# A change to a kernel

A Trainium2 kernel in Tile. Each change is traced through the code before it is run; then its result is given, and at the end why.

## The inputs

From the reference program:

~~~python
kernel_name = 'mk_gnn_ffn_d2_gnn_r8_2711c7'
~~~

The reference program's inputs, by name, type and shape:

~~~text
x: float32 [12500, 256]
src: int32 [212500]
dst: int32 [212500]
L0_gnn_W: float32 [256, 256]
L0_gnn_att_src: float32 [4, 64]
L0_gnn_att_dst: float32 [4, 64]
L0_gnn_bias: float32 [256]
L0_ffn_Wr: float32 [256, 8]
L0_ffn_br: float32 [8]
L0_ffn_W1: float32 [8, 256, 256]
L0_ffn_b1: float32 [8, 256]
L0_ffn_g1: float32 [8, 256]
L0_ffn_be1: float32 [8, 256]
L0_ffn_m1: float32 [8, 256]
L0_ffn_v1: float32 [8, 256]
L0_ffn_W2: float32 [8, 256, 256]
L0_ffn_b2: float32 [8, 256]
L0_ffn_g2: float32 [8, 256]
L0_ffn_be2: float32 [8, 256]
L0_ffn_m2: float32 [8, 256]
L0_ffn_v2: float32 [8, 256]
L0_ffn_Wo: float32 [8, 256, 256]
L0_ffn_bo: float32 [8, 256]
L1_gnn_W: float32 [256, 256]
L1_gnn_att_src: float32 [8, 32]
L1_gnn_att_dst: float32 [8, 32]
L1_gnn_bias: float32 [256]
L1_gnn_gamma: float32 [256]
L1_gnn_beta: float32 [256]
L1_ffn_W_gat: float32 [256, 16]
L1_ffn_att_src: float32 [4, 4]
L1_ffn_att_dst: float32 [4, 4]
L1_ffn_b_gat: float32 [16]
L1_ffn_ln_gamma: float32 [16]
L1_ffn_ln_beta: float32 [16]
L1_ffn_W1: float32 [4, 256, 512]
L1_ffn_b1: float32 [4, 512]
L1_ffn_W2: float32 [4, 512, 256]
L1_ffn_b2: float32 [4, 256]
L1_ffn_edge_index: int32 [2, 131072]
~~~

## The kernel

This version passes the check below. Parts that the changes do not touch are left out, as marked.

~~~python
from contextlib import ExitStack
import concourse.bass as bass
import concourse.tile as tile
from concourse import mybir
from concourse.bass import ds
F32 = mybir.dt.float32
F32R = mybir.dt.float32r
BF16 = mybir.dt.bfloat16
I32 = mybir.dt.int32
AF = mybir.ActivationFunctionType
ALU = mybir.AluOpType
AX = mybir.AxisListType
PSUM = bass.MemoryType.PSUM
DRAM = bass.MemoryType.DRAM
N = 12500
D = 256
P = 128
NT = 125
NTILE = N // NT
NPAIR = NTILE // 2
E0 = 212500
R0, C0 = 125, 1700
EG = 131072
RG, CG = 128, 1024
T0 = 18
TG = 17
NTG = 66
NTH = 104
FP = 64
BP = 2560
# ... lines 31 to 33 left out
def window(ap, dims):
    return bass.AP(ap.tensor, ap.offset, dims, runtime_checks=ap.runtime_checks)
class Graph:
    def __init__(self, H, W, T, E, blk, nblk):
        self.H, self.W, self.T, self.E = H, W, T, E
        self.C = W // H
        self.ROW = W + 2 * H
        self.blk, self.nblk = blk, nblk
        self.eps_den = None
# ... lines 43 to 45 left out
def _build(ctx, tc, nc, d, out, stop, force_slow):
    v, s, pe, gp, sy = nc.vector, nc.scalar, nc.tensor, nc.gpsimd, nc.sync
    s.preload_act_table_set("natural_log_exp_and_others")
    cp = ctx.enter_context(tc.tile_pool(name="const", bufs=1))
    dr = ctx.enter_context(tc.tile_pool(name="dram", bufs=1, space=DRAM))
    g0 = Graph(4, D, T0, E0, SB0, E0 // SB0)
    g1 = Graph(8, D, T0, E0, SB0, E0 // SB0)
    g2 = Graph(4, 16, TG, EG, SBG, EG // SBG)
    g0.tab = dr.tile([N, g0.ROW], F32, name="tab0")
    g1.tab = dr.tile([N, g1.ROW], F32, name="tab1")
    g2.tab = dr.tile([N, g2.ROW], F32, name="tab2")
    g0.srcp = g1.srcp = dr.tile([E0 + BP], I32, name="srcp0")
    g0.dlp = g1.dlp = dr.tile([FP + E0 + BP], BF16, name="dlp0")
    g2.srcp = dr.tile([EG + BP], I32, name="srcp2")
    g2.dlp = dr.tile([FP + EG + BP], BF16, name="dlp2")
# ... lines 61 to 63 left out
    g2.dsti = dst2
    x2d = dr.tile([N, D], F32, name="x2d")
    x3d = dr.tile([N, D], F32, name="x3d")
# ... lines 67 to 69 left out
    ident = cp.tile([P, P], F32, name="ident")
    anti = cp.tile([P, P], F32, name="anti")
    identb = cp.tile([P, P], BF16, name="identb")
# ... lines 73 to 75 left out
    gp.iota(iorow_i, pattern=[[1, P]], base=0, channel_multiplier=0)
    gp.iota(iocol_i, pattern=[[1, 1]], base=0, channel_multiplier=1)
# ... lines 78 to 101 left out
    def attw(pool, g, name, w, asrc, adst):
        H, W = g.H, g.W
        wc = pool.tile([P, 2, g.ROW], F32, name=f"wc{name}")
        sy.dma_start(wc[:, :, 0:W], w.rearrange("(k p) c -> p k c", p=P))
        with tc.tile_pool(name=f"attw{name}", bufs=1) as tp:
# ... lines 107 to 109 left out
            for k in range(2):
                for q in range(2):
                    pr = tp.tile([P, W], F32, name=f"pr{k}{q}")
# ... lines 113 to 117 left out
    def pads(g, pp):
        pi = pp.tile([P, BP // P], I32, name="pi")
        pb = pp.tile([P, FP], BF16, name="pb")
# ... lines 121 to 135 left out
    def row_starts(g, pp, pps, df, rows, cols, nt, name):
# ... lines 137 to 140 left out
        pr = pps.tile([P, 512], F32, name="mm")
# ... lines 142 to 156 left out
        pr2 = pps.tile([P, 512], F32, name="mm")
# ... lines 158 to 166 left out
        mx = pp.tile([1, 2], F32, name="mx")
# ... lines 168 to 175 left out
    with tc.tile_pool(name="pre0", bufs=1) as pp, tc.tile_pool(name="pre0p", bufs=1, space=PSUM) as pps:
# ... lines 177 to 203 left out
    g2.rpi = cp.tile([1, NTH], I32, name="rpi2")
    def sort_steps(pp, pps):
# ... lines 206 to 223 left out
        cur = [ka, kb]
# ... lines 225 to 236 left out
                pt = pps.tile([P, 512], F32, name="mm")
# ... lines 238 to 286 left out
    def rstd_of(sp, var, eps, name):
        sh = list(var.shape)
        vp = sp.tile(sh, F32, name=f"vp{name}")
        v.tensor_scalar(vp, var, eps, None, ALU.add)
        y = sp.tile(sh, F32, name=f"ry{name}")
        s.activation(y, vp, AF.Ln)
        s.activation(y, y, AF.Exp, scale=-0.5)
        t = sp.tile(sh, F32, name=f"rt{name}")
        if sh[1] == 1:
            v.scalar_tensor_tensor(t, y, vp, y, ALU.mult, ALU.mult)
        else:
            v.tensor_tensor(t, y, vp, ALU.mult)
            v.tensor_tensor(t, t, y, ALU.mult)
        v.tensor_scalar(t, t, -0.5, 1.5, ALU.mult, ALU.add)
        v.tensor_tensor(y, y, t, ALU.mult)
        return y
    def layernorm(sp, xt, name):
        n = xt.shape[0]
        st = sp.tile([n, 6], F32, name=f"bst{name}")
        v.bn_stats(st, xt)
        mv = sp.tile([n, 2], F32, name=f"bmv{name}")
        v.bn_aggr(mv, st)
        y = rstd_of(sp, mv[:, 1:2], 1e-5, name)
        xn = sp.tile([n, D], F32, name=f"xn{name}")
        v.tensor_scalar(xn, xt, mv[:, 0:1], y, ALU.subtract, ALU.mult)
        return xn
    def turned(pm, xn):
        pt = pm.tile([P, 2, NT], F32, name="mm")
        for k in range(2):
            pe.transpose(pt[:, k, :], xn[:, k * P : (k + 1) * P], ident[:NT, :NT])
        return pt
    def table(sp, pm, g, wc, xT, i):
        pt = pm.tile([P, 512], F32, name="mm")
        for k in range(2):
            pe.matmul(pt[:NT, : g.ROW], xT[:, k, :], wc[:, k, :], start=(k == 0), stop=(k == 1))
        row = sp.tile([NT, g.ROW], F32, name="row", bufs=1)
        s.copy(row, pt[:NT, : g.ROW])
        sy.dma_start(g.tab[ds(i * NT, NT), :], row)
    def load_own(sp, g, i, bufs=None, name="own"):
        own = sp.tile([NT, g.ROW], F32, name=name, bufs=bufs)
# ... lines 327 to 339 stand in the diff
            self.Q = [k.tile([P, 2, H, T], F32, name=f"Q{q}") for q in range(2)]
            self.z = [k.tile([P, 3 * H], F32, name=f"z{q}") for q in range(2)]
            self.fz = [k.tile([P, 3 * H], BF16, name=f"fz{q}") for q in range(2)]
            self.S = [k.tile([2 * H, P + 1], F32, name=f"S{q}") for q in range(2)]
            for q in range(2):
                v.memset(self.Q[q], NEG)
                v.memset(self.z[q], 0.0)
                v.memset(self.fz[q], 0.0)
                v.memset(self.S[q], NEG)
# ... lines 349 to 355 stand in the diff
            if self.next == len(self.chunks):
                return
            i, q = self.chunks[self.next]
            self.next += 1
            if q == 0:
                self.m[i] = self.pre(i)
            m, g = self.m[i], self.g
            H, T, W = g.H, g.T, g.W
            t0, n = self.cols[q]
            R = self.r.tile([P, self.ch, g.ROW], F32, name="R")
            for t in range(n):
                gp.indirect_dma_start(
                    out=R[:, t, :], out_offset=None, in_=g.tab[:, :],
                    in_offset=bass.IndirectOffsetOnAxis(ap=m["idx"][:, t0 + t : t0 + t + 1], axis=0))
            asc = m["asc"]
            s.copy(asc[:, 0, :, t0 : t0 + n], R[:, 0:n, W : W + H].rearrange("p t h -> p h t"))
# ... lines 372 to 377 stand in the diff
            par = i % 2
            m = dict(i=i, R=[])
            idx = w.tile([P, T + 1], I32, name="idx", bufs=3)
            v.tensor_copy(idx[0:1, T : T + 1], g.rpi[0:1, i : i + 1])
            st = sy.value_load(idx[0:1, T : T + 1], min_val=0, max_val=g.E)
            sy.dma_start(idx[:, 0:T], g.srcp[ds(st, P * T)].rearrange("(p t) -> p t", t=T))
            dlw = w.tile([P, T + 2], BF16, name="dlw")
# ... lines 385 to 391 stand in the diff
            v.tensor_copy(prs[:, 0, :], a)
            v.tensor_tensor(r1, a, prs[:, 0, :], ALU.subtract)
            v.tensor_copy(prs[:, 1, :], r1)
            v.tensor_tensor(prs[:, 2, :], r1, prs[:, 1, :], ALU.subtract)
            oht = drow.rearrange("p (e t) -> p e t", t=T)
            v.tensor_scalar(oht, oht, iocol[:NT, par : par + 1], None, ALU.is_equal)
            aos = w.tile([P, 2, H, T], F32, name="aos")
            if self.wide:
                ao = self.pm.tile([P, 512], F32, name="mm")
                ao = ao[:, : T * 6 * H].rearrange("p (t q a) -> p t q a", t=T, q=3)
                for t in range(T):
                    pe.matmul(ao[:, t], oht[:, :, t], prs, start=True, stop=True)
                av = [ao[:, :, q, :].rearrange("p t (a h) -> p a h t", a=2) for q in range(3)]
                s.copy(aos, av[0])
                for q in (1, 2):
                    for a2 in range(2):
                        v.tensor_tensor(aos[:, a2], aos[:, a2], av[q][:, a2], ALU.add)
            else:
                ao = self.pm.tile([P, 512], F32, name="mm")
                ao = ao[:, : T * 2 * H].rearrange("p (t a) -> p t a", t=T)
                for t in range(T):
                    for q in range(3):
                        pe.matmul(ao[:, t, :], oht[:, :, t], prs[:, q, :], start=(q == 0), stop=(q == 2))
                s.copy(aos, ao.rearrange("p t (a h) -> p a h t", a=2))
            nb = w.tile([P, T + 1], F32, name="nb")
            v.tensor_tensor(nb, dlw[:, 1 : T + 2], dlw[:, 0 : T + 1], ALU.not_equal)
            v.tensor_scalar(nb, nb, NEG, None, ALU.mult)
            nbm = w.tile([P, T], F32, name="nbm")
            v.tensor_scalar(nbm, nb[:, 0:T], -1.0, NEG, ALU.mult, ALU.add)
            Q, fz = self.Q[par], self.fz[par]
            v.tensor_copy(Q[:, 0, :, 1:T], nb[:, 1:T].unsqueeze(1).to_broadcast([P, H, T - 1]))
            v.tensor_copy(Q[:, 1, :, 1:T], nb[:, T - 1 : 0 : -1].unsqueeze(1).to_broadcast([P, H, T - 1]))
            fm = w.tile([P, 2, T], F32, name="fm")
            v.tensor_tensor_scan(fm[:, 0, :], nb[:, 0:T], zeros[:, :T], 0.0, ALU.add, ALU.min)
            v.tensor_tensor_scan(fm[:, 1, :], nb[:, T:0:-1], zeros[:, :T], 0.0, ALU.add, ALU.min)
            ib = w.tile([P, 1], F32, name="ib")
            v.tensor_reduce(ib, nb[:, 1:T], AX.X, ALU.min)
            v.tensor_tensor(
                fz.rearrange("p (a h) -> p a h", h=H)[:, 0:3:2, :],
                nb[:, 0 : T + 1 : T].unsqueeze(2).to_broadcast([P, 2, H]),
                ib.unsqueeze(2).to_broadcast([P, 2, H]), ALU.add)
            pc = self.pc.tile([P, 2 * P + 2 * H], F32, name="pc")
            pe.matmul(pc[: 2 * H, 0:P], fz[:, 0 : 2 * H], identb, start=True, stop=False)
            pe.matmul(pc[: 2 * H, 0:P], fz[:, H : 3 * H], antib, start=False, stop=True)
            fs = w.tile([2 * H, P], BF16, name="fs")
            s.copy(fs, pc[: 2 * H, 0:P])
            es = w.tile([P, H, T], F32, name="es")
            v.tensor_tensor(es, aos[:, 0], aos[:, 1], ALU.add)
# ... lines 440 to 446 stand in the diff
            H, T, W, ROW = g.H, g.T, g.W, g.ROW
            par = m["i"] % 2
            Q, z, S = self.Q[par], self.z[par], self.S[par]
            aos, fm, fs, pc, es, asc = (m[k] for k in ("aos", "fm", "fs", "pc", "es", "asc"))
            v.tensor_copy(asc[:, 1], asc[:, 0, :, ::-1])
            sc = w.tile([P, 2, H, T], F32, name="sc")
            v.tensor_tensor_scan(
                sc.rearrange("p a h t -> p (a h t)"), Q.rearrange("p a h t -> p (a h t)"),
                asc.rearrange("p a h t -> p (a h t)"), NEG, ALU.add, ALU.max)
            v.tensor_copy(z.rearrange("p (a h) -> p a h", h=H)[:, 0:3:2, :], sc[:, :, :, T - 1])
            pe.matmul(pc[: 2 * H, P : 2 * P], z[:, 0 : 2 * H], ident, start=True, stop=False)
            pe.matmul(pc[: 2 * H, P : 2 * P], z[:, H : 3 * H], anti, start=False, stop=True)
            v.tensor_tensor_scan(S[:, 1 : P + 1], fs, pc[: 2 * H, P : 2 * P], NEG, ALU.add, ALU.max)
            srv = w.tile([2 * H, P], F32, name="srv")
            s.copy(srv, S[:, P - 1 :: -1])
# ... lines 462 to 468 stand in the diff
            v.tensor_tensor(sc, sc, e2, ALU.max)
            seg = w.tile([P, H, T], F32, name="seg")
            v.tensor_tensor(seg, sc[:, 0], sc[:, 1, :, ::-1], ALU.max)
            v.tensor_tensor(seg, seg, aos[:, 0], ALU.max)
            v.tensor_tensor(seg, seg, aos[:, 1], ALU.add)
            v.scalar_tensor_tensor(seg, seg, 0.2, seg, ALU.mult, ALU.max)
            v.tensor_tensor(e2[:, 0], asc[:, 0], aos[:, 1], ALU.add)
# ... lines 476 to 499 stand in the diff
                for t in range(n):
                    pe.matmul(U[:NT], oh[:, t, :], R[:, t, :], start=(t0 + t == 0), stop=(t0 + t == T - 1))
                self.gather()
                yield
            return U[:NT], m["own"]
    class SlowPools:
        def __init__(self, c):
            self.w = c.enter_context(tc.tile_pool(name="sw", bufs=1))
            self.p = c.enter_context(tc.tile_pool(name="sp", bufs=1, space=PSUM))
            k = c.enter_context(tc.tile_pool(name="sk", bufs=1))
            self.base = k.tile([P, 1], F32, name="base")
    def slow_ranges(g, c, name):
        k = c.enter_context(tc.tile_pool(name="srk", bufs=1))
        rng = k.tile([1, 2 * NTH], I32, name=f"rng{name}")
        nb, blk = g.nblk, g.blk
        rows = R0 if g is not g2 else RG
        per = nb // rows
        with tc.tile_pool(name="sr", bufs=1) as pp, tc.tile_pool(name="srp", bufs=1, space=PSUM) as pps:
            di = pp.tile([rows, per, blk], I32, name="di")
# ... lines 519 to 521 left out
            for q, op in enumerate((ALU.max, ALU.min)):
                bm = pp.tile([rows, per], F32, name=f"bm{q}")
                v.tensor_reduce(bm, df, AX.X, op)
                sy.dma_start(bmm[q, 0:nb].rearrange("(p a) -> p a", a=per), bm)
            b1 = pp.tile([NTH, nb], F32, name="b1")
            b2 = pp.tile([NTH, nb], F32, name="b2")
# ... lines 528 to 544 left out
            for q in range(2):
                pr = pps.tile([1, NTH], F32, name="pr")
# ... lines 547 to 549 left out
    def agg_slow(sl, g, i, rng, own):
        H, W, ROW, C, B = g.H, g.W, g.ROW, g.C, g.blk
# ... lines 552 to 556 left out
        acc = w.tile([NT, ROW], F32, name="acc")
        v.memset(acc, 0.0)
        def block(e):
# ... lines 560 to 563 left out
            R = w.tile([B, ROW], F32, name="sR")
# ... lines 565 to 570 left out
            oh = w.tile([B, NT], F32, name="soh")
            v.tensor_scalar(oh, iorow[:B, :NT], rel, None, ALU.is_equal)
            return R, oh
        with tc.For_i(lo, hi, 1) as e:
            R, oh = block(e)
            ohm = w.tile([B, NT], F32, name="ohm")
            v.tensor_scalar(ohm, oh, -NEG, NEG, ALU.mult, ALU.add)
            for h in range(H):
                X = w.tile([B, NT], F32, name="X")
# ... lines 580 to 582 left out
                mx = w.tile([NT, 1], F32, name="smx")
# ... lines 584 to 591 left out
        es = w.tile([NT, H], F32, name="es")
# ... lines 593 to 596 left out
        with tc.For_i(lo, hi, 1) as e:
            R, oh = block(e)
            pt = sl.p.tile([NT, B], F32, name="px")
            pe.transpose(pt, oh, ident[:B, :B])
            ohT = w.tile([NT, B], F32, name="ohT")
            v.tensor_copy(ohT, pt)
            pa = sl.p.tile([B, 2 * H], F32, name="pa")
            pe.matmul(pa, ohT, adm, start=True, stop=True)
            ee = w.tile([B, H], F32, name="ee")
            v.tensor_tensor(ee, R[:, W : W + H], pa[:, 0:H], ALU.add)
            v.scalar_tensor_tensor(ee, ee, 0.2, ee, ALU.mult, ALU.max)
            v.tensor_tensor(ee, ee, pa[:, H : 2 * H], ALU.subtract)
            v.tensor_scalar(ee, ee, 0.0, None, ALU.min)
            s.activation(R[:, W : W + H], ee, AF.Exp)
            Rh = R[:, 0:W].rearrange("p (h c) -> p h c", h=H)
            v.tensor_tensor(Rh, Rh, R[:, W : W + H].unsqueeze(2).to_broadcast([B, H, C]), ALU.mult)
            pu = sl.p.tile([NT, W + H], F32, name="spu")
            pe.matmul(pu, oh, R[:, 0 : W + H], start=True, stop=True)
            v.tensor_tensor(acc[:, 0 : W + H], acc[:, 0 : W + H], pu, ALU.add)
        return acc
    def normalised(sp, g, U, own, y=None):
        H, W, ROW, C = g.H, g.W, g.ROW, g.C
        dw = sp.tile([NT, 2 * H], F32, name="dw")
        s.copy(dw, U[:, W:ROW])
        ws = sp.tile([NT, H], F32, name="ws")
# ... lines 622 to 629 stand in the diff
        yv = y.rearrange("p (h c) -> p h c", h=H)
        v.tensor_tensor(yv, own[:, 0:W].rearrange("p (h c) -> p h c", h=H), ws.unsqueeze(2).to_broadcast([NT, H, C]), ALU.mult)
        v.tensor_tensor(y, y, U[:, 0:W], ALU.add)
        v.tensor_tensor(yv, yv, tot.unsqueeze(2).to_broadcast([NT, H, C]), ALU.mult)
        return y
    def split(eng, hi, lo, x):
        s.copy(hi, x)
        eng.tensor_tensor(lo, x, hi, ALU.subtract)
    def mm3(ps, wh, wl, xh, xl, first, last):
        pe.matmul(ps, wh, xh, start=first, stop=False)
        pe.matmul(ps, wh, xl, start=False, stop=False)
        pe.matmul(ps, wl, xh, start=False, stop=last)
    E8 = 8
    wA = ctx.enter_context(ExitStack())
    wp = wA.enter_context(tc.tile_pool(name="wp", bufs=1))
    WF = []
    for n in ("W1", "W2", "Wo"):
        WF.append((wp.tile([P, E8, 2, D], F32R, name=f"{n}h"), wp.tile([P, E8, 2, D], F32R, name=f"{n}l")))
    Wrh = wp.tile([P, 2, E8], F32R, name="Wrh")
    Wrl = wp.tile([P, 2, E8], F32R, name="Wrl")
    bo = wp.tile([E8, D], F32, name="bo")
    sy.dma_start(bo, d["L0_ffn_bo"])
    bias0 = bcast(wp, "bias0", d["L0_gnn_bias"], D)
# ... lines 653 to 655 left out
    with ExitStack() as c0:
        k0 = c0.enter_context(tc.tile_pool(name="k0", bufs=1))
        sp = c0.enter_context(tc.tile_pool(name="p0", bufs=2))
        pm = c0.enter_context(tc.tile_pool(name="p0p", bufs=2, space=PSUM))
        pw = c0.enter_context(tc.tile_pool(name="p0w", bufs=1, space=PSUM))
        wc0 = attw(k0, g0, "0", d["L0_gnn_W"], d["L0_gnn_att_src"], d["L0_gnn_att_dst"])
        def ffn0_weights():
            wr = k0.tile([P, 2, E8], F32, name="wr")
            sy.dma_start(wr, d["L0_ffn_Wr"].rearrange("(k p) e -> p k e", p=P))
            split(v, Wrh, Wrl, wr)
            for l in "12":
# ... lines 667 to 679 left out
                sb = wp.tile([P, 16], F32, name=f"shift{l}")
# ... lines 681 to 683 left out
            for l, n in enumerate(("W1", "W2", "Wo")):
                wf = k0.tile([P, E8, 2, D], F32, name="wf")
                sy.dma_start(wf, d[f"L0_ffn_{n}"].rearrange("e (k p) c -> p e k c", p=P))
                if l < 2:
                    sb = k0.tile([P, E8, D], F32, name="sbb")
# ... lines 689 to 695 left out
        GR = 4
        work = ffn0_weights()
        for q in range(NTILE // GR):
            x4 = sp.tile([NT, GR, D], F32, name="x4")
            sy.dma_start(x4, d["x"][ds(q * GR * NT, GR * NT), :].rearrange("(a p) c -> p a c", p=NT))
            st = sp.tile([NT, GR, 6], F32, name="st4")
            mv = sp.tile([NT, GR, 2], F32, name="mv4")
# ... lines 703 to 717 left out
                    pt = pm.tile([P, 512], F32, name="pr")
# ... lines 719 to 726 left out
        for _ in work:
            pass
    def softmax8(sp, lg):
        mx = sp.tile([NT, 1], F32, name="gmx")
        v.tensor_reduce(mx, lg, AX.X, ALU.max)
        v.tensor_scalar(mx, mx, -1.0, None, ALU.mult)
        ex = sp.tile([NT, E8], F32, name="gex", bufs=4)
        sm = sp.tile([NT, 1], F32, name="gsm")
        s.activation(ex, lg, AF.Exp, bias=mx, accum_out=sm)
# ... lines 736 to 738 left out
    def phase1_edges(sp, pm, pr, agg):
        xh = sp.tile([P, 2, 2 * NT], F32R, name="xh")
        xl = sp.tile([P, 2, 2 * NT], F32R, name="xl")
        x1, gw = [], []
        for k in range(2):
            i = pr * 2 + k
            kk = slice(k * NT, (k + 1) * NT)
            xt = sp.tile([NT, D], F32, name="xt")
            sy.dma_start(xt, d["x"][ds(i * NT, NT), :])
            U, own = yield from agg(i)
# ... lines 749 to 756 left out
            pg = pm.tile([P, 512], F32, name="mm")
# ... lines 758 to 763 left out
            pw = pm.tile([P, 512], F32, name="mm")
            pe.transpose(pw[:E8, :NT], w, ident[:NT, :NT])
            wT = sp.tile([E8, NT], F32, name="wT")
            s.copy(wT, pw[:E8, :NT])
            pb = pm.tile([P, 512], F32, name="mm")
# ... lines 769 to 772 left out
    def phase1_experts(sp, pm, xh, xl, x1, gw):
        def hidden(e, l, hh, hl):
            wh, wl = WF[l]
            ps = pm.tile([P, 2, 2 * NT], F32, name="mm")
            hf = sp.tile([P, 2, 2 * NT], F32, name="hf")
            for j in range(2):
                jj = slice(j * P, (j + 1) * P)
                for c in range(2):
                    mm3(ps[:, j], wh[:, e, c, jj], wl[:, e, c, jj], hh[:, c, :], hl[:, c, :], c == 0, c == 1)
                s.activation(hf[:, j], ps[:, j], AF.Relu, bias=shifts[l][:, 2 * e + j : 2 * e + j + 1])
            nh = sp.tile([P, 2, 2 * NT], F32R, name="hh", bufs=4)
            nl = sp.tile([P, 2, 2 * NT], F32R, name="hl", bufs=4)
            split(v, nh, nl, hf)
            return nh, nl
        def outer(e, hh, hl):
            wh, wl = WF[2]
            for k in range(2):
                kk = slice(k * NT, (k + 1) * NT)
                po = pm.tile([P, 512], F32, name="mm")
                for c in range(2):
                    mm3(po[:NT, :D], hh[:, c, kk], hl[:, c, kk], wh[:, e, c, :], wl[:, e, c, :], c == 0, c == 1)
                v.scalar_tensor_tensor(x1[k], po[:NT, :D], gw[k][:, e : e + 1], x1[k], ALU.mult, ALU.add)
        h1, h2 = {}, {}
        for e in range(E8 + 2):
            if e < E8:
                h1[e] = hidden(e, 0, xh, xl)
            if 1 <= e <= E8:
                h2[e - 1] = hidden(e - 1, 1, *h1.pop(e - 1))
            if e >= 2:
                outer(e - 2, *h2.pop(e - 2))
            yield
    def phase1_rows(sp, pm, pr, x1):
        for k in range(2):
            i = pr * 2 + k
            sy.dma_start(x2d[ds(i * NT, NT), :], x1[k])
            xn = layernorm(sp, x1[k], "a")
            xTk = sp.tile([P, 2, NT], F32, name="xTk", bufs=1)
            s.copy(xTk, turned(pm, xn))
            yield
            table(sp, pm, g1, wc1, xTk, i)
            yield
    def done(gen):
        while True:
            try:
                next(gen)
            except StopIteration as e:
                return e.value
    def woven(*gens):
        todo = sorted((lo + (hi - lo) * (q + 1) / n, j) for j, (g, n, lo, hi) in enumerate(gens) for q in range(n))
        for _, j in todo:
            next(gens[j][0], None)
        return [done(g[0]) for g in gens]
    def stepped(sl, g, rng):
        def f(i):
            own = load_own(sl.w, g, i)
            u = agg_slow(sl, g, i, rng, own)
            v.tensor_scalar(sl.base, sl.base, float(NT), None, ALU.add)
            return u, own
            yield
        return f
    fl0 = nc.values_load(flag0[0:1, 0:1], min_val=0, max_val=1)
    with tc.If(fl0 > 0) as cmp:
        with ExitStack() as c:
            sp = c.enter_context(tc.tile_pool(name="s1", bufs=2))
            pm = c.enter_context(tc.tile_pool(name="pm1", bufs=2, space=PSUM))
            pf = c.enter_context(tc.tile_pool(name="pf1", bufs=3, space=PSUM))
            ed = Edges(c, pm, g0, NTILE, 3, 10, True, 1)
            state = {}
            none = iter(())
            for pr in range(NPAIR + 2):
                ed_ = phase1_edges(sp, pm, pr, ed.sums) if pr < NPAIR else none
                ex = phase1_experts(sp, pf, *state[pr - 1]) if 1 <= pr <= NPAIR else none
                ro = phase1_rows(sp, pm, pr - 2, state.pop(pr - 2)[2]) if pr >= 2 else none
                state[pr] = woven((ed_, 18, 0.0, 0.9), (ex, 10, 0.0, 1.0), (ro, 4, 0.0, 0.4))[0]
    with cmp.Else():
        with ExitStack() as c:
            rng = slow_ranges(g0, c, "0")
            sl = SlowPools(c)
            sp = c.enter_context(tc.tile_pool(name="s1", bufs=2))
            pm = c.enter_context(tc.tile_pool(name="pm1", bufs=3, space=PSUM))
            v.memset(sl.base, 0.0)
            with tc.For_i(0, NPAIR, 1) as pr:
                st = done(phase1_edges(sp, pm, pr, stepped(sl, g0, rng)))
# ... lines 856 to 858 left out
    def dump(xd):
        with tc.tile_pool(name="dbg", bufs=2) as sp:
# ... lines 861 to 866 left out
    E4 = 4
    w1 = ctx.enter_context(tc.tile_pool(name="w1", bufs=1))
    V1 = [w1.tile([P, E4, 2, 512], F32R, name=f"V1{q}") for q in "hl"]
    V2 = [w1.tile([P, E4, 4, D], F32R, name=f"V2{q}") for q in "hl"]
    b2 = w1.tile([E4, D], F32, name="b2")
    b1 = w1.tile([P, 16], F32, name="b1")
    lt = w1.tile([NT, E4, E4], F32, name="lt")
    bgat = bcast(w1, "bgat", d["L1_ffn_b_gat"], 16)
    lng = bcast(w1, "lng", d["L1_ffn_ln_gamma"], 16)
    lnb = bcast(w1, "lnb", d["L1_ffn_ln_beta"], 16)
# ... lines 877 to 880 left out
        pt = pps.tile([P, 512], F32, name="mm")
# ... lines 882 to 900 left out
    def phase2_tile(sp, pm, k, i, half, pair, agg):
        xt = sp.tile([NT, D], F32, name="xt")
        sy.dma_start(xt, x2d[ds(i * NT, NT), :])
        U, own = done(agg(i))
        y = normalised(sp, g1, U, own)
        v.tensor_tensor(y, y, k["bias"], ALU.add)
# ... lines 907 to 919 left out
    with tc.If(fl0 > 0) as cmp:
        with ExitStack() as c:
# ... lines 922 to 924 left out
            pm = c.enter_context(tc.tile_pool(name="pm2", bufs=4, space=PSUM))
            ed = Edges(c, pm, g1, NTILE, 3, 14, False)
            sorting = sort_steps(pp, pm)
            weights = ffn1_weights(pp, pm)
            for i in range(NTILE):
                phase2_tile(sp, pm, kk, i, i % 2, i // 2, ed.sums)
                for _ in range(2):
                    next(sorting, None)
                if i % 6 == 3:
                    next(weights, None)
            for _ in sorting:
                pass
            for _ in weights:
                pass
    with cmp.Else():
        with ExitStack() as c:
            with tc.tile_pool(name="t2", bufs=1) as pp, tc.tile_pool(name="pm2", bufs=3, space=PSUM) as pm:
                for _ in sort_steps(pp, pm):
                    pass
                for _ in ffn1_weights(pp, pm):
                    pass
            rng = slow_ranges(g1, c, "1")
            sl = SlowPools(c)
            kk = phase2_constants(c.enter_context(tc.tile_pool(name="k2", bufs=1)))
            sp = c.enter_context(tc.tile_pool(name="s2", bufs=2))
            pm = c.enter_context(tc.tile_pool(name="pm2", bufs=3, space=PSUM))
            v.memset(sl.base, 0.0)
            with tc.For_i(0, NPAIR, 1) as pr:
                for h in range(2):
                    phase2_tile(sp, pm, kk, pr * 2 + h, h, pr, stepped(sl, g1, rng))
# ... lines 955 to 1031 stand in the diff
                    for c in range(2):
                        mm3(ps[:, j2], V1[0][:, e, c, jj], V1[1][:, e, c, jj], xh[:, c, :], xl[:, c, :], c == 0, c == 1)
# ... lines 1034 to 1067 stand in the diff
            sl = SlowPools(c)
            sp = c.enter_context(tc.tile_pool(name="s3", bufs=2))
# ... lines 1070 to 1076 stand in the diff
    "L0_ffn_g2", "L0_ffn_be2", "L0_ffn_m2", "L0_ffn_v2", "L0_ffn_Wo", "L0_ffn_bo", "L1_gnn_W", "L1_gnn_att_src",
    "L1_gnn_att_dst", "L1_gnn_bias", "L1_gnn_gamma", "L1_gnn_beta", "L1_ffn_W_gat", "L1_ffn_att_src",
    "L1_ffn_att_dst", "L1_ffn_b_gat", "L1_ffn_ln_gamma", "L1_ffn_ln_beta", "L1_ffn_W1", "L1_ffn_b1", "L1_ffn_W2",
    "L1_ffn_b2", "L1_ffn_edge_index",
]
def kernel(**inputs):
    import numpy as np
    import concourse.bacc as bacc
    from concourse.bass_utils import run_bass_kernel_spmd
    nc = bacc.Bacc("TRN2", target_bir_lowering=False, num_devices=1)
    arrays, d = {}, {}
    for name in _INS:
        a = np.ascontiguousarray(inputs[name])
        arrays[f"in_{name}"] = a
        d[name] = nc.dram_tensor(f"in_{name}", a.shape, mybir.dt.from_np(a.dtype), kind="ExternalInput").ap()
    out = nc.dram_tensor("out", (N, D), F32, kind="ExternalOutput").ap()
# ... lines 1093 to 1096 left out
~~~

## The check

Each version is built for the chip and then run in the instruction-level simulator with its race detector on. The run must end, and the outputs must be finite and agree with the reference within bounds. A version can fail by a data race, a semaphore race, a deadlock, NaN or inf, wrong values, a read of memory that it has not written, or a refusal by the build. The simulator fills memory that was never written with NaN and refuses most reads of bytes that still belong to an earlier tile. Tile gives a tile its slot at its first write; tiles of one tag take their slots in the order in which the code first writes them, while other ready work may be reordered; a deadlock over slots is found when the kernel is built.

## Change 1, to the kernel above

~~~diff
--- before.py
+++ after.py
@@ -327,13 +327,13 @@
         sy.dma_start(own, g.tab[ds(i * NT, NT), :])
         return own
     class Edges:
-        def __init__(self, c, pm, g, nt, ch, ring, wide, pu=2):
+        def __init__(self, c, pm, g, nt, ch, ring, wide, pu=2, group=0, tail=0):
             self.g, self.nt, self.ch, self.wide = g, nt, ch, wide
             self.w = c.enter_context(tc.tile_pool(name="fw", bufs=2))
             self.r = c.enter_context(tc.tile_pool(name="fr", bufs=ring))
-            self.pm = pm
+            self.pm, self.group, self.tail = pm, group, tail
             self.pc = c.enter_context(tc.tile_pool(name="fpc", bufs=1, space=PSUM))
-            self.pu = c.enter_context(tc.tile_pool(name="fpu", bufs=pu, space=PSUM))
+            self.pu = c.enter_context(tc.tile_pool(name="fpu", bufs=pu, space=PSUM)) if pu else None
             self.ph = c.enter_context(tc.tile_pool(name="fph", bufs=1, space=PSUM))
             k = c.enter_context(tc.tile_pool(name="fk", bufs=1))
             H, T = g.H, g.T
@@ -349,7 +349,7 @@
             self.cols = [(t, min(ch, T - t)) for t in range(0, T, ch)]
             self.chunks = [(i, q) for i in range(nt) for q in range(len(self.cols))]
             self.next = 0
-            self.m = {}
+            self.m, self.X, self.og_of = {}, {}, {}
             for _ in range(ring):
                 self.gather()
         def gather(self):
@@ -372,6 +372,17 @@
             m["R"].append(R)
             if t0 + n == T:
                 self.chain(m)
+        def own(self, i):
+            if not self.group:
+                return load_own(self.w, self.g, i, 3)
+            q, j = divmod(i, self.group)
+            if j == 0:
+                n = min(self.group, self.nt - i)
+                self.og = self.og_of[q] = self.w.tile([NT, self.group, self.g.ROW], F32, name="own", bufs=5)
+                sy.dma_start(
+                    self.og[:, 0:n],
+                    self.g.tab[ds(i * NT, n * NT), :].rearrange("(a p) c -> p a c", p=NT))
+            return self.og[:, j]
         def pre(self, i):
             g, w = self.g, self.w
             H, T, W, ROW = g.H, g.T, g.W, g.ROW
@@ -385,7 +396,7 @@
             sy.dma_start(dlw, window(g.dlp[ds(st + (FP - 1), P * T + 2)], [[T, P], [1, T + 2]]))
             drow = w.tile([NT, P * T], BF16, name="drow")
             sy.dma_start(drow, g.dlp[ds(st + FP, P * T)].partition_broadcast(NT))
-            own = load_own(w, g, i, 3)
+            own = m["own"] = self.own(i)
             a = own[:, W:ROW]
             prs = w.tile([NT, 3, 2 * H], BF16, name="prs")
             r1 = w.tile([NT, 2 * H], F32, name="r1")
@@ -440,7 +451,7 @@
             v.scalar_tensor_tensor(es, es, 0.2, es, ALU.mult, ALU.max)
             v.tensor_tensor(es, es, nbm.unsqueeze(1).to_broadcast([P, H, T]), ALU.add)
             asc = w.tile([P, 2, H, T], F32, name="asc")
-            m.update(idx=idx, own=own, oht=oht, aos=aos, fm=fm, fs=fs, pc=pc, es=es, asc=asc)
+            m.update(idx=idx, oht=oht, aos=aos, fm=fm, fs=fs, pc=pc, es=es, asc=asc)
             return m
         def chain(self, m):
             g, w = self.g, self.w
@@ -462,7 +473,13 @@
             pc2 = pc[:, 2 * P :]
             pe.matmul(pc2[:, 0:H], S[:, 0:P], ident[: 2 * H, 0:H], start=True, stop=True)
             pe.matmul(pc2[:, H : 2 * H], srv, ident[: 2 * H, H : 2 * H], start=True, stop=True)
-            e2 = w.tile([P, 2, H, T], F32, name="e2")
+            if self.group:
+                q, j = divmod(m["i"], self.group)
+                if j == 0:
+                    self.X[q] = self.window(q)
+                e2 = self.X[q][1][:, j]
+            else:
+                e2 = w.tile([P, 2, H, T], F32, name="e2")
             v.tensor_tensor(
                 e2, fm.unsqueeze(2).to_broadcast([P, 2, H, T]),
                 pc2.rearrange("p (a h) -> p a h", a=2).unsqueeze(3).to_broadcast([P, 2, H, T]), ALU.add)
@@ -476,24 +493,40 @@
             v.scalar_tensor_tensor(e2[:, 0], e2[:, 0], 0.2, e2[:, 0], ALU.mult, ALU.max)
             v.tensor_tensor(e2[:, 0], e2[:, 0], seg, ALU.subtract)
             v.tensor_tensor(e2[:, 1], es, seg, ALU.subtract)
+            if self.group:
+                return
             e2v = e2.rearrange("p a h t -> p (a h) t")
             for (t0, n), R in zip(self.cols, m["R"]):
                 s.activation(R[:, 0:n, W:ROW].rearrange("p t a -> p a t"), e2v[:, :, t0 : t0 + n], AF.Exp)
-        def sums(self, i):
-            if i >= self.nt:
-                return None, load_own(self.w, self.g, i, 2, "own_alone")
+        def window(self, q):
+            H, T = self.g.H, self.g.T
+            n = self.group * 2 * H * T
+            x = self.w.tile([P, n + self.tail], F32, name="X", bufs=5)
+            gp.memset(x[:, n:], 0.0)
+            if (q + 1) * self.group > self.nt:
+                v.memset(x[:, 0:n], 0.0)
+            return x, x[:, 0:n].rearrange("p (j a h t) -> p j a h t", j=self.group, a=2, h=H), x[:NT, n:]
+        def sums(self, i, U=None):
             g, w, m = self.g, self.w, self.m.pop(i)
-            H, T, W, C = g.H, g.T, g.W, g.C
+            H, T, W, ROW, C = g.H, g.T, g.W, g.ROW, g.C
             ohs = []
             for t0, n in self.cols:
-                po = self.ph.tile([P, 8, P], BF16, name="po")
-                for t in range(n):
-                    pe.transpose(po[:, t, :NT], m["oht"][:, :, t0 + t], identb[:NT, :NT])
                 oh = w.tile([P, self.ch, NT], F32, name="oh", bufs=4)
-                s.copy(oh[:, 0:n, :], po[:, 0:n, :NT])
+                for b in range(0, n, 8):
+                    nb = min(8, n - b)
+                    po = self.ph.tile([P, 8, P], BF16, name="po")
+                    for t in range(nb):
+                        pe.transpose(po[:, t, :NT], m["oht"][:, :, t0 + b + t], identb[:NT, :NT])
+                    s.copy(oh[:, b : b + nb, :], po[:, 0:nb, :NT])
                 ohs.append(oh)
+            if self.group:
+                q, j = divmod(i, self.group)
+                X = self.X[q][1][:, j].rearrange("p a h t -> p t (a h)")
+                for (t0, n), R in zip(self.cols, m["R"]):
+                    gp.tensor_copy(R[:, 0:n, W:ROW], X[:, t0 : t0 + n])
             yield
-            U = self.pu.tile([P, g.ROW], F32, name="U")
+            if U is None:
+                U = self.pu.tile([P, g.ROW], F32, name="U")
             for (t0, n), R, oh in zip(self.cols, m["R"], ohs):
                 Rh = R[:, 0:n, 0:W].rearrange("p t (h c) -> p t h c", h=H)
                 v.tensor_tensor(Rh, Rh, R[:, 0:n, W : W + H].unsqueeze(3).to_broadcast([P, n, H, C]), ALU.mult)
@@ -622,8 +655,6 @@
         v.scalar_tensor_tensor(ws, dw[:, 0:H], 0.0, dw[:, H : 2 * H], ALU.is_equal, ALU.add)
         tot = sp.tile([NT, H], F32, name="tot")
         v.tensor_tensor(tot, dw[:, 0:H], ws, ALU.add)
-        if g.eps_den:
-            v.tensor_scalar(tot, tot, g.eps_den, None, ALU.add)
         v.reciprocal(tot, tot)
         if y is None:
             y = sp.tile([NT, W], F32, name=f"y{W}", bufs=1)
@@ -955,77 +986,96 @@
     if stop == "p2":
         return dump(x3d)
     g2.eps_den = 1e-16
-    def gates(sp, g, U, own):
-        if U is None:
-            y = sp.tile([NT, 16], F32, name="y16", bufs=1)
-            v.tensor_scalar(y, own[:, 0:16], 1.0 / (1.0 + g.eps_den), None, ALU.mult)
-        else:
-            y = normalised(sp, g, U, own)
-        v.tensor_tensor(y, y, bgat, ALU.add)
-        st = sp.tile([NT, 6], F32, name="gst")
-        v.bn_stats(st, y)
-        mv = sp.tile([NT, 2], F32, name="gmv")
-        v.bn_aggr(mv, st)
-        r = rstd_of(sp, mv[:, 1:2], 1e-5, "g")
-        v.tensor_scalar(y, y, mv[:, 0:1], r, ALU.subtract, ALU.mult)
-        v.tensor_tensor(y, y, lng, ALU.mult)
-        v.tensor_tensor(y, y, lnb, ALU.add)
-        sco = sp.tile([NT, E4], F32, name="sco")
-        v.tensor_reduce(sco, y.rearrange("p (h e) -> p e h", h=4), AX.X, ALU.add)
+    def rsqrt(sp, x, name):
+        sh = list(x.shape)
+        b = sp.tile(sh, I32, name=f"qb{name}")
+        v.tensor_scalar(b, x.bitcast(I32), 1, None, ALU.logical_shift_right)
+        f = sp.tile(sh, F32, name=f"qf{name}")
+        v.tensor_scalar(f, b, -1.0, float(0x5F3759DF), ALU.mult, ALU.add)
+        v.tensor_copy(b, f)
+        y = b.bitcast(F32)
+        for q in range(4):
+            t = sp.tile(sh, F32, name=f"qt{name}")
+            v.tensor_tensor(t, y, x, ALU.mult)
+            v.tensor_tensor(t, t, y, ALU.mult)
+            v.tensor_scalar(t, t, -0.5, 1.5, ALU.mult, ALU.add)
+            z = sp.tile(sh, F32, name=f"qy{name}", bufs=2)
+            v.tensor_tensor(z, y, t, ALU.mult)
+            y = z
+        return y
+    def wide(t, n, m=16):
+        return t.unsqueeze(1).to_broadcast([NT, n, m])
+    def gate_scores(sp, y, n, name):
+        v.tensor_tensor(y, y, wide(bgat, n), ALU.add)
+        mu = sp.tile([NT, n], F32, name=f"mu{name}")
+        v.tensor_reduce(mu, y, AX.X, ALU.add)
+        v.tensor_scalar(mu, mu, 1.0 / 16, None, ALU.mult)
+        v.tensor_tensor(y, y, mu.unsqueeze(2).to_broadcast([NT, n, 16]), ALU.subtract)
+        sq = sp.tile([NT, n, 16], F32, name=f"sq{name}")
+        v.tensor_tensor(sq, y, y, ALU.mult)
+        var = sp.tile([NT, n], F32, name=f"var{name}")
+        v.tensor_reduce(var, sq, AX.X, ALU.add)
+        v.tensor_scalar(var, var, 1.0 / 16, 1e-5, ALU.mult, ALU.add)
+        r = rsqrt(sp, var, name)
+        v.tensor_tensor(y, y, r.unsqueeze(2).to_broadcast([NT, n, 16]), ALU.mult)
+        v.tensor_tensor(y, y, wide(lng, n), ALU.mult)
+        v.tensor_tensor(y, y, wide(lnb, n), ALU.add)
+        sco = sp.tile([NT, n, E4], F32, name=f"sco{name}")
+        v.tensor_reduce(sco, y.rearrange("p n (h e) -> p n e h", h=4), AX.X, ALU.add)
         v.tensor_scalar(sco, sco, 0.25, None, ALU.mult)
-        sa = sco.unsqueeze(2).to_broadcast([NT, E4, E4])
-        sb = sco.unsqueeze(1).to_broadcast([NT, E4, E4])
-        gt = sp.tile([NT, E4, E4], F32, name="gt")
-        eq = sp.tile([NT, E4, E4], F32, name="eq")
+        mx = sp.tile([NT, n], F32, name=f"gmx{name}")
+        v.tensor_reduce(mx, sco, AX.X, ALU.max)
+        return sco, mx.unsqueeze(2).to_broadcast([NT, n, E4])
+    def gate_weights(sp, sco, ex, w, name):
+        n = sco.shape[1]
+        gt = sp.tile([NT, n, E4, E4], F32, name=f"gt{name}")
+        eq = sp.tile([NT, n, E4, E4], F32, name=f"eq{name}")
+        sa = sco.unsqueeze(3).to_broadcast([NT, n, E4, E4])
+        sb = sco.unsqueeze(2).to_broadcast([NT, n, E4, E4])
         v.tensor_tensor(gt, sb, sa, ALU.is_gt)
         v.tensor_tensor(eq, sb, sa, ALU.is_equal)
-        v.tensor_tensor(eq, eq, lt, ALU.mult)
+        v.tensor_tensor(eq, eq, lt.unsqueeze(1).to_broadcast([NT, n, E4, E4]), ALU.mult)
         v.tensor_tensor(gt, gt, eq, ALU.add)
-        rk = sp.tile([NT, E4], F32, name="rk")
+        rk = sp.tile([NT, n, E4], F32, name=f"rk{name}")
         v.tensor_reduce(rk, gt, AX.X, ALU.add)
-        mx = sp.tile([NT, 1], F32, name="gmx")
-        v.tensor_reduce(mx, sco, AX.X, ALU.max)
-        v.tensor_scalar(mx, mx, -1.0, None, ALU.mult)
-        ex = sp.tile([NT, E4], F32, name="gex4")
-        s.activation(ex, sco, AF.Exp, bias=mx)
-        v.scalar_tensor_tensor(ex, rk, 1.5, ex, ALU.is_lt, ALU.mult)
-        sm = sp.tile([NT, 1], F32, name="gsm")
-        v.tensor_reduce(sm, ex, AX.X, ALU.add)
+        v.scalar_tensor_tensor(w, rk, 1.5, ex, ALU.is_lt, ALU.mult)
+        sm = sp.tile([NT, n], F32, name=f"gsm{name}")
+        v.tensor_reduce(sm, w, AX.X, ALU.add)
         v.reciprocal(sm, sm)
-        v.tensor_scalar(ex, ex, sm, None, ALU.mult)
-        return ex
-    def phase3_gates(sp, pm, pr, agg):
-        acc, gw = [], []
-        for k in range(2):
-            i = pr * 2 + k
-            xt = sp.tile([NT, D], F32, name="xt", bufs=6)
-            sy.dma_start(xt, x3d[ds(i * NT, NT), :])
-            U, own = done(agg(i))
-            w = gates(sp, g2, U, own)
-            wk = sp.tile([NT, E4], F32, name="wk", bufs=6)
-            v.tensor_copy(wk, w)
-            gw.append(wk)
-            pw = pm.tile([P, 512], F32, name="mm")
-            pe.transpose(pw[:E4, :NT], w, ident[:NT, :NT])
-            wT = sp.tile([E4, NT], F32, name="wT")
-            s.copy(wT, pw[:E4, :NT])
-            pb = pm.tile([P, 512], F32, name="mm")
-            pe.matmul(pb[:NT, :D], wT, b2, start=True, stop=True)
-            v.tensor_tensor(xt, xt, pb[:NT, :D], ALU.add)
-            acc.append(xt)
-        return acc, gw
-    def phase3_nodes(sp, pm, pr, acc, gw):
+        v.tensor_tensor(w, w, sm.unsqueeze(2).to_broadcast([NT, n, E4]), ALU.mult)
+    def attended(sp, g, U, own, n, name):
+        H, W, ROW, C = g.H, g.W, g.ROW, g.C
+        dw = sp.tile([NT, n, 2 * H], F32, name=f"dw{name}")
+        s.copy(dw, U[:, :, W:ROW])
+        ws = sp.tile([NT, n, H], F32, name=f"ws{name}")
+        v.scalar_tensor_tensor(ws, dw[:, :, 0:H], 0.0, dw[:, :, H : 2 * H], ALU.is_equal, ALU.add)
+        tot = sp.tile([NT, n, H], F32, name=f"tot{name}")
+        v.tensor_tensor(tot, dw[:, :, 0:H], ws, ALU.add)
+        v.tensor_scalar(tot, tot, g.eps_den, None, ALU.add)
+        v.reciprocal(tot, tot)
+        y = sp.tile([NT, n, W], F32, name=f"y{name}")
+        yv = y.rearrange("p n (h c) -> p n h c", h=H)
+        v.tensor_tensor(
+            yv, own[:, :, 0:W].rearrange("p n (h c) -> p n h c", h=H),
+            ws.unsqueeze(3).to_broadcast([NT, n, H, C]), ALU.mult)
+        v.tensor_tensor(y, y, U[:, :, 0:W], ALU.add)
+        v.tensor_tensor(yv, yv, tot.unsqueeze(3).to_broadcast([NT, n, H, C]), ALU.mult)
+        return y
+    def phase3_experts(sp, pf, pr, gw):
         xT = sp.tile([P, 2, 2 * NT], F32, name="xTp")
         sy.dma_start(xT, xt3d[ds(pr, 1)].rearrange("o p (c f) -> (o p) c f", c=2))
+        acc = sp.tile([NT, 2, D], F32, name="acc")
+        sy.dma_start(acc, x3d[ds(pr * 2 * NT, 2 * NT), :].rearrange("(a p) c -> p a c", p=NT))
         xh = sp.tile([P, 2, 2 * NT], F32R, name="xh")
         xl = sp.tile([P, 2, 2 * NT], F32R, name="xl")
         split(v, xh, xl, xT)
-        for e in range(E4):
+        yield
+        def hidden(e):
             hf = sp.tile([P, 4, 2 * NT], F32, name="hf")
             hh = sp.tile([P, 4, 2 * NT], F32R, name="hh")
             hl = sp.tile([P, 4, 2 * NT], F32R, name="hl")
             for jp in range(2):
-                ps = pm.tile([P, 2, 2 * NT], F32, name="mm")
+                ps = pf.tile([P, 2, 2 * NT], F32, name="mm")
                 for j2 in range(2):
                     j = jp * 2 + j2
                     jj = slice(j * P, (j + 1) * P)
@@ -1034,34 +1084,91 @@
                     s.activation(hf[:, j], ps[:, j2], AF.Gelu, bias=b1[:, 4 * e + j : 4 * e + j + 1])
                 jq = slice(2 * jp, 2 * jp + 2)
                 split(v, hh[:, jq], hl[:, jq], hf[:, jq])
+            return hh, hl
+        def outer(e, hh, hl):
             for k in range(2):
                 kk = slice(k * NT, (k + 1) * NT)
-                po = pm.tile([P, 512], F32, name="mm")
+                po = pf.tile([P, 512], F32, name="mm")
                 for c in range(4):
                     mm3(po[:NT, :D], hh[:, c, kk], hl[:, c, kk], V2[0][:, e, c, :], V2[1][:, e, c, :], c == 0, c == 3)
-                v.scalar_tensor_tensor(acc[k], po[:NT, :D], gw[k][:, e : e + 1], acc[k], ALU.mult, ALU.add)
+                v.scalar_tensor_tensor(acc[:, k], po[:NT, :D], gw[:, k, e : e + 1], acc[:, k], ALU.mult, ALU.add)
+        h = {}
+        for e in range(E4 + 1):
+            if e < E4:
+                h[e] = hidden(e)
+                yield
+            if e > 0:
+                outer(e - 1, *h.pop(e - 1))
+                yield
         for k in range(2):
-            sy.dma_start(out[ds((pr * 2 + k) * NT, NT), :], acc[k])
+            pw = pf.tile([P, 512], F32, name="mm")
+            pe.transpose(pw[:E4, :NT], gw[:, k], ident[:NT, :NT])
+            wT = sp.tile([E4, NT], F32, name="wT")
+            s.copy(wT, pw[:E4, :NT])
+            pb = pf.tile([P, 512], F32, name="mm")
+            pe.matmul(pb[:NT, :D], wT, b2, start=True, stop=True)
+            v.tensor_tensor(acc[:, k], acc[:, k], pb[:NT, :D], ALU.add)
+        sy.dma_start(out[ds(pr * 2 * NT, 2 * NT), :].rearrange("(a p) c -> p a c", p=NT), acc)
+    GQ = 4
+    def phase3_edges(sp, ed, pu, q):
+        n = min(GQ, NTG - q * GQ)
+        U = pu.tile([P, GQ, g2.ROW], F32, name="U")
+        for j in range(n):
+            yield from ed.sums(q * GQ + j, U[:, j])
+        y = attended(sp, g2, U[:NT, 0:n], ed.og_of.pop(q)[:, 0:n], n, f"e{n}")
+        return gate_scores(sp, y, n, f"e{n}")
     flb = cp.tile([1, 1], I32, name="flagb")
     v.tensor_tensor(flb, flag0, flag2, ALU.mult)
     fl2 = nc.values_load(flb[0:1, 0:1], min_val=0, max_val=1)
     with tc.If(fl2 > 0) as cmp:
         with ExitStack() as c:
             sp = c.enter_context(tc.tile_pool(name="s3", bufs=2))
-            pm = c.enter_context(tc.tile_pool(name="pm3", bufs=4, space=PSUM))
-            ed = Edges(c, pm, g2, NTG, 6, 9, True)
-            order, rest = [], list(range(NTG // 2, NPAIR))
-            for pr in range(NTG // 2):
-                order.append(pr)
-                if pr % 2 == 1 and rest:
-                    order.append(rest.pop(0))
-            order += rest
-            prev = None
-            for pr in order + [None]:
-                cur = (pr, *phase3_gates(sp, pm, pr, ed.sums)) if pr is not None else None
-                if prev is not None:
-                    phase3_nodes(sp, pm, *prev)
-                prev = cur
+            pf = c.enter_context(tc.tile_pool(name="pf3", bufs=4, space=PSUM))
+            pm = c.enter_context(tc.tile_pool(name="pm3", bufs=1, space=PSUM))
+            pu = c.enter_context(tc.tile_pool(name="pu3", bufs=1, space=PSUM))
+            nr = NTILE - NTG
+            wr = c.enter_context(tc.tile_pool(name="k3", bufs=1)).tile([NT, nr, E4], F32, name="wr")
+            with tc.tile_pool(name="r3", bufs=1) as rp:
+                o = rp.tile([NT, nr, g2.ROW], F32, name="own_rest")
+                sy.dma_start(o, g2.tab[ds(NTG * NT, nr * NT), :].rearrange("(a p) c -> p a c", p=NT))
+                y = rp.tile([NT, nr, 16], F32, name="y_rest")
+                v.tensor_scalar(y, o[:, :, 0:16], 1.0 / (1.0 + g2.eps_den), None, ALU.mult)
+                sco, mx = gate_scores(rp, y, nr, "r")
+                ex = rp.tile([NT, nr, E4], F32, name="ex_rest")
+                v.tensor_tensor(ex, sco, mx, ALU.subtract)
+                s.activation(ex, ex, AF.Exp)
+                gate_weights(rp, sco, ex, wr, "r")
+            ed = Edges(c, pm, g2, NTG, TG, 10, True, 0, GQ, GQ * E4)
+            rest = [(pr, wr[:, 2 * pr - NTG : 2 * pr - NTG + 2]) for pr in range(NTG // 2, NPAIR)]
+            nq = -(-NTG // GQ)
+            for pr, w in rest[:3]:
+                done(phase3_experts(sp, pf, pr, w))
+            rest = rest[3:]
+            scores = None
+            for q in range(nq + 1):
+                x, _, tail = ed.X[q] if q < nq else ed.window(q)
+                pairs = []
+                if scores is not None:
+                    sco, mx = scores
+                    n = sco.shape[1]
+                    tv = tail[:, 0 : n * E4].rearrange("p (n e) -> p n e", e=E4)
+                    v.tensor_tensor(tv, sco, mx, ALU.subtract)
+                s.activation(x, x, AF.Exp)
+                if scores is not None:
+                    w = sp.tile([NT, GQ, E4], F32, name="wk", bufs=3)
+                    gate_weights(sp, sco, tv, w[:, 0:n], f"e{n}")
+                    pairs = [((q - 1) * GQ // 2 + k, w[:, 2 * k : 2 * k + 2]) for k in range(n // 2)]
+                for _ in range(2 if q == 0 else 1 if q < 6 or q > 10 else 0):
+                    if rest:
+                        pairs.append(rest.pop(0))
+                gens = [(phase3_experts(sp, pf, pr, w), 9, k / len(pairs), (k + 1) / len(pairs)) for k, (pr, w) in enumerate(pairs)]
+                scores = None
+                if q < nq:
+                    scores = woven((phase3_edges(sp, ed, pu, q), 9, 0.0, 1.0), *gens)[0]
+                else:
+                    pairs = [done(g[0]) for g in gens]
+            for pr, w in rest:
+                done(phase3_experts(sp, pf, pr, w))
     with cmp.Else():
         with ExitStack() as c:
             rng = slow_ranges(g2, c, "2")
@@ -1070,7 +1177,16 @@
             pm = c.enter_context(tc.tile_pool(name="pm3", bufs=3, space=PSUM))
             v.memset(sl.base, 0.0)
             with tc.For_i(0, NPAIR, 1) as pr:
-                phase3_nodes(sp, pm, pr, *phase3_gates(sp, pm, pr, stepped(sl, g2, rng)))
+                gw = sp.tile([NT, 2, E4], F32, name="gw")
+                for k in range(2):
+                    u, own = done(stepped(sl, g2, rng)(pr * 2 + k))
+                    y = attended(sp, g2, u.unsqueeze(1), own.unsqueeze(1), 1, "s")
+                    sco, mx = gate_scores(sp, y, 1, "s")
+                    ex = sp.tile([NT, 1, E4], F32, name="exs")
+                    v.tensor_tensor(ex, sco, mx, ALU.subtract)
+                    s.activation(ex, ex, AF.Exp)
+                    gate_weights(sp, sco, ex, gw[:, k : k + 1], "s")
+                done(phase3_experts(sp, pm, pr, gw))
 _INS = [
     "x", "src", "dst", "L0_gnn_W", "L0_gnn_att_src", "L0_gnn_att_dst", "L0_gnn_bias", "L0_ffn_Wr", "L0_ffn_br",
     "L0_ffn_W1", "L0_ffn_b1", "L0_ffn_g1", "L0_ffn_be1", "L0_ffn_m1", "L0_ffn_v1", "L0_ffn_W2", "L0_ffn_b2",
~~~

### Trace

1. The hunks in order.
   - `Edges.__init__`: new `group`, `tail`, with the `fpu` pool optional.
   - State: dictionaries `X` and `og_of`.
   - `own(i)`: grouped tile `own` [125,4,24], `bufs=5`.
   - `pre`: `m["own"]` is set there and leaves `m.update`.
   - `chain`: `e2` becomes a slice of tile `X`, and its Exp is dropped.
   - `window`: `X` [128, 544+16], `bufs=5`.
   - `sums`: transposes in blocks of 8, `gp.tensor_copy` from `X` into `R`, `U` optional; the `i >= nt` branch goes.
   - `normalised`: the eps line goes.
   - Phase 3: batched gate functions, `phase3_experts` as a generator, `phase3_edges`, new driver, new slow body.

2. PSUM. The fast branch opens `pf3` 4, `pm3` 1, `pu3` 1, `fpc` 1 and `fph` 1, which is 8 banks. The largest tiles are the `[P, 512]` F32 ones at 512·4 = 2048 B and `po` at 8·128·2 = 2048 B; `ps` takes 2·250·4 = 2000 B, and `ao` uses 17·24·4 = 1632 B of its `[P, 512]` tile. Each fits a bank, so the total closes at exactly 8.

3. SBUF. `oh` grows to 17·125·4·4 = 34000 B, `R` is 10·1632 = 16320 B and `X` is 5·2240 = 11200 B. `V1` and `V2` hold 65536 B, and the experts' tiles about 40 KB. That leaves room in 208 KiB unless something large in the omitted lines stays open; the full total cannot be formed.

4. Is each `X[q]` complete at its Exp? `cols` is `[(0, 17)]` because `ch` is `TG` = 17, so one gather makes one tile and its chain. `__init__` gathers tiles 0 to 9. At driver step q, 10+4q tiles are traced and 4q+4 are needed: 10 against 4 at q=0, 42 against 36 at q=8. At q=16 all 66 exist; tiles 64 and 65 fill j=0,1, and `if (q + 1) * self.group > self.nt` (68 > 66) clears the rest first. The tail is cleared by `gp.memset(x[:, n:], 0.0)`. Nothing in `x` is unwritten at `s.activation(x, x, AF.Exp)`.

5. Can slots lock? `drow` has two slots, yet ten tiles are gathered ahead. Exp of `X[0]` needs chain 3, thus `drow` 3, which waits for the transposes of `sums(1)`. Those need `oh` slot 1 of 4 and the single `po`, neither of which depends on the Exp. For q in general, `oh` 4q+1 waits for the matmuls of tile 4q-3, which belong to the previous window. There is no cycle. During step q, windows q to q+3 are live in 5 slots, and `own` likewise. `pc` i+1 waits only for chain i, traced right after its `pre`.

6. Four accumulation groups share one bank in `U`. Each group runs `start=(t0 + t == 0)` to `stop`, and the next group's start clears only written bits. By the Trainium skill's PSUM page the data of finished groups remains. The groups are traced one after another, and the bank is read only by `attended` after all of them. This closes provided PE order is kept.

7. New operands. `gp.tensor_copy(R[:, 0:n, W:ROW], X[:, t0 : t0 + n])` touches SBUF only. The view `p a h t -> p t (a h)` merges since the stride of a is H times that of h, giving 8 columns for 16:24. `attended` reads one PSUM operand per Vector instruction, with at most three free dims. `rsqrt` shifts the int32 bits, forms magic minus b in fp32, converts back and refines four times, which is adequate.

8. The 34 tiles without edges. `wr` holds tiles 66 to 99, and `wr[:, 2 * pr - NTG : 2 * pr - NTG + 2]` for pr 33 to 49 gives 0:2 up to 32:34. These 17 pairs write `out` rows 8250 to 12499. Their weights are computed before use.

9. Who writes `out` rows 0 to 8249? Only `phase3_experts` for pairs 0 to 32, and these enter `pairs` only under `if scores is not None`. So the value of `scores` must be followed:
   `scores = woven((phase3_edges(sp, ed, pu, q), 9, 0.0, 1.0), *gens)[0]`.
   `woven` calls `next(gens[j][0], None)` n times per generator, then `done(g[0])`, which returns `e.value` of the StopIteration it catches.

10. Yields of `phase3_edges` for q=0, n=4. `sums` has one `yield` after the one-hots and one per chunk after `self.gather()`. With one chunk that is 2 per tile and 8 in all. `attended` and `gate_scores` are plain functions, and `phase3_edges` has no yield of its own. Calls 1 to 8 of `next` stop at the eight yields. Call 9 resumes after the eighth, runs `attended` and `gate_scores`, and returns `(sco, mx)`. That StopIteration is absorbed by the default `None` in `next(..., None)`, and its value is lost. `done` then calls `next` on an exhausted generator, catches a StopIteration without a value and returns `None`.

11. Does the count 9 disagree with the passing phase 1 use? There `(ed_, 18, ...)` has 2·(1+6) = 14 yields from `sums` plus any in the omitted lines of `phase1_edges`. Since `*state[pr - 1]` unpacks a real tuple, at least 18 yields must exist there. The rule "steps not above yields" therefore holds in phase 1. In `phase3_experts` the yields are 1+4+4 = 9 and its steps are 9, so `done` performs its tail; its value is unused in any case. For `phase3_edges` the numbers are 9 steps against 8 yields, so the rule is broken.

12. Middle and last trips. At q=8, n=4, the count is again 8 yields and 9 steps: `None`. At q=16, n=2, there are 4 yields: `None`. So `scores` is `None` at every loop head from q=1 to 17. No `gate_weights` is emitted for tiles with edges, and `pairs` contains only items of `rest`. At q=17, `ed.window(17)` is cleared and exponentiated, and `gens` is empty or holds rest pairs. No Python error arises, as unpacking `sco, mx = scores` is guarded. The build continues.

13. Effect on the output. `sy.dma_start(out[ds(pr * 2 * NT, 2 * NT), :]...` is emitted for pr 33 to 49 only in the fast branch. The `Else` branch writes all pairs, but runs only when the flag product is not positive. The flag's computation is omitted; the ordinary inputs evidently aim at the fast path. Rows 0 to 8249 of `out` are then never written, and the simulator's fill leaves NaN there.

14. Remaining places. Removing the eps line from `normalised` matters not: only g2 ever had eps, and it now uses `attended`. In the slow branch `stepped(...)` is driven by `done` directly, so its value is kept. The `k3` pool stays open while `r3` closes before `Edges`, which is ordinary reuse.

15. Weighing. The lost return value is certain on every schedule and needs no timing. Space, PSUM groups and slot order close as far as the printed lines show. The forecast is that the build succeeds, the run ends, and two thirds of the output rows remain at the NaN fill. A smaller chance is that the unwritten output holds finite values and is reported as wrong.

Verdict before the run: it produces NaN or inf (chance of passing: 5 in 100).

### Result

The version produced NaN or inf.

~~~text
output 0 (12500, 256): relative error nan (under 2e-2 is asked for); farthest at (0, 0): nan for -1.099380612373352; 2112000 of 3200000 elements are not finite
~~~

## Trying a fix

Steps 10 to 13 found it: the 2112000 non-finite elements are 8250 rows times 256. Edge steps must equal yields, 2n. With scores restored, three expert generators can open before any tail frees one of two `acc` slots; a tenth expert step traces each tail in time.

~~~diff
--- before.py
+++ after.py
@@ -1162,8 +1162,8 @@
                     if rest:
                         pairs.append(rest.pop(0))
-                gens = [(phase3_experts(sp, pf, pr, w), 9, k / len(pairs), (k + 1) / len(pairs)) for k, (pr, w) in enumerate(pairs)]
+                gens = [(phase3_experts(sp, pf, pr, w), 10, k / len(pairs), (k + 1) / len(pairs)) for k, (pr, w) in enumerate(pairs)]
                 scores = None
                 if q < nq:
-                    scores = woven((phase3_edges(sp, ed, pu, q), 9, 0.0, 1.0), *gens)[0]
+                    scores = woven((phase3_edges(sp, ed, pu, q), 2 * min(GQ, NTG - q * GQ), 0.0, 1.0), *gens)[0]
                 else:
                     pairs = [done(g[0]) for g in gens]
~~~

Eight steps, or four in the last window, stop at the final yield, so `done` receives the scores and pairs 0 to 32 are written. Expert values are unused, so the tenth step loses nothing. New are the `gate_weights` tiles, about 2 KB, and the never-exercised numerics of the edge path; interleaved groups in `U` remain a small risk. A pass is likely. Chance of passing: 83 in 100.

The patched version passed the check.

The run confirms the cured fault: scores reach the driver and the check accepts the edge rows; the patched version was not run on a chip. "Edge steps must equal yields, 2n" is too strict: fewer steps also keep the value, since `done` runs the remainder. The edge numerics up to the scores were emitted in change 1 too; only their results were dropped. The groups in `U` are not interleaved in the code: each tile's matmuls are traced without a yield between them. The tenth expert step was not tested alone, so the `acc` lock is unproven. Nothing of the change is given up. `woven` still discards a value when overstepped; its `next(gens[j][0], None)` is the other place to mend.

## Why change 1 failed

The deciding rule is Python's, seen in the code: a return value travels only in the first StopIteration, and the default `None` of `next` swallows it. Phase 1 passes through the same `woven` lines, protected because its step count evidently did not exceed its yields. A chip would be harmed too: the fast branch holds no instruction that writes those rows; NaN is only the simulator's fill (not run on a chip).

The trace in hindsight. The forecast was right, and steps 9 to 12 decided it. Step 13 guessed that "the ordinary inputs evidently aim at the fast path", as the flag's computation is left out; the count of bad elements supports it. The finite remainder agrees with step 8's 17 pairs. Step 11 inferred from the printed `*state[pr - 1]` that `phase1_edges` has at least 18 yields, some of them in left-out lines; the build reaching a run supports it. Step 1 is too broad on `chain`: `e2` becomes a slice of `X` and the Exp goes only where `self.group` is set, and phases 1 and 2 keep both as they were. Step 3's space total could not be formed; the builds accepted both versions. The slot order of step 5 and the bank sharing of step 6 also stand in the patched version, which passed with the edge scores in use.

To carry over. When a generator with a return value is driven by `next(g, None)` a fixed number of times, count its yields for the new chunking, the short last trip included: one call too many discards the value silently. Then check that every output row still has a store in each branch of the emitted program.
